# A change to a kernel

A Trainium2 kernel in raw Bass. Each change is traced through the code before it is run; then its result is given, and at the end why.

## The inputs

From the reference program:

~~~python
kernel_name = 'mk_adj_resnorm_d2_adj_r2_e3c0b6'
_drawn_inputs = setup_inputs
def setup_inputs(seed: int=0):
    np.random.seed(seed)
    _w = jnp.asarray
    def _rec_inputs():
        import jax
        import jax.numpy as jnp
        _gk = jax.random.key(seed)
        x = -0.001003 + 1 * jax.random.normal(jax.random.fold_in(_gk, 1), (6144, 128), jnp.float32)
        _w = (1.0 + jnp.arange(6144, dtype=jnp.float32)) ** (-0.5)
        _w = _w / _w.mean()
        _pij = jnp.clip(0.000325521 * _w[:, None] * _w[None, :], 0.0, 1.0)
        _a = jax.random.uniform(jax.random.fold_in(_gk, 2), (6144, 6144)) < _pij
        adj = _a.astype(jnp.int32)
        return (x, adj)
    x, adj = _rec_inputs()
    def _L0_gnn_setup():
        import jax, jax.numpy as jnp
        import numpy as np
        M = 6144
        N = 6144
        D = 128
        TEMPERATURE = 0.07
        NEG_PAD = jnp.float32(-2 ** 32 + 1)
        key = jax.random.key(seed)
        k1, k2, k3, k4 = jax.random.split(key, 4)
        xx_anchor = jax.random.normal(k1, (M, D), dtype=jnp.float32)
        inp = jax.random.normal(k2, (N, D), dtype=jnp.float32)
        adj = (jax.random.uniform(k3, (M, N)) < 0.002).astype(jnp.int32)
        limit = jnp.sqrt(6.0 / (D + D)).astype(jnp.float32)
        weight = jax.random.uniform(k4, (D, D), minval=-limit, maxval=limit, dtype=jnp.float32)
        return {'xx_anchor': xx_anchor, 'input': inp, 'adj': adj, 'weight': weight}
    _L0_gnn_all = _L0_gnn_setup()
    _L0_gnn_in = {k: v for k, v in _L0_gnn_all.items() if k in ('input', 'weight')}
    del _L0_gnn_all
    def _L1_gnn_setup():
        import jax, jax.numpy as jnp
        import numpy as np
        ALPHA = 0.2
        NEG_BIG = -9000000000000000.0
        key = jax.random.key(seed)
        k1, k2, k3, k4 = jax.random.split(key, 4)
        N, F_IN, F_OUT = (4096, 128, 128)
        h = jax.random.normal(k1, (N, F_IN), dtype=jnp.float32)
        adj = jax.random.randint(k2, (N, N), 0, 2, dtype=jnp.int32)
        W = jax.random.normal(k3, (F_IN, F_OUT), dtype=jnp.float32) * (1.0 / np.sqrt(F_IN))
        a = jax.random.normal(k4, (2 * F_OUT, 1), dtype=jnp.float32) * (1.0 / np.sqrt(2 * F_OUT))
        return {'h': h, 'adj': adj, 'W': W, 'a': a}
    _L1_gnn_all = _L1_gnn_setup()
    _L1_gnn_in = {k: v for k, v in _L1_gnn_all.items() if k in ('W', 'a')}
    del _L1_gnn_all
    return {'x': x, 'adj': adj, 'L0_gnn_input': _L0_gnn_in['input'], 'L0_gnn_weight': _L0_gnn_in['weight'], 'L1_gnn_W': _L1_gnn_in['W'], 'L1_gnn_a': _L1_gnn_in['a']}
def setup_inputs(seed=0):
    import zlib
    import numpy as np
    out = dict(_drawn_inputs(seed))
    spreads = {}
    factors = {}
    for name, (base, spread) in spreads.items():
        noise = np.random.default_rng([zlib.crc32(name.encode()), seed]).standard_normal(out[name].shape)
        drawn = base * np.exp(spread * noise) if base else spread * noise
        out[name] = jnp.asarray(drawn.astype(out[name].dtype))
    for name, factor in factors.items():
        out[name] = (out[name] * factor).astype(out[name].dtype)
    return out
~~~

## The kernel

This version passes the check below. Parts that the changes do not touch are left out, as marked.

~~~python
from contextlib import ExitStack
from math import log
import concourse.bass as bass
from concourse import mybir
P = 128
W_SC = 1024
W_GR = 512
W_PC = 2048
SPLIT = 64.0
Q_SPLIT = 4.0
TEMPERATURE = 0.07
ALPHA = 0.2
EPS = 1e-5
P_SCALE = 4096.0
MASKED = -2.0 ** 100
QK_LEAD = 9
MASK_LEAD = 8
EXP_LEAD = 2
RELU_LEAD = (9, 10)
PV_LAG = 2
F32 = mybir.dt.float32
F16 = mybir.dt.float16
BF16 = mybir.dt.bfloat16
I32 = mybir.dt.int32
ALU = mybir.AluOpType
ACT = mybir.ActivationFunctionType
AX_X = mybir.AxisListType.X
def two_layer_graph_attention(nc, x, adj, inp, w0, w1, a, out):
    N, D = x.shape
    TILES = N // P
    CH = N // W_SC
    GR = N // W_GR
    PC = N // W_PC
    BLK = W_GR // P
    PAIRS = TILES // 2
    S_TOT = TILES * CH
    RING = 2 * CH
    CPP = W_PC // W_SC
    VEC_PIECE = PC - 1
    POOL_L0 = TILES * (PC - 1)
    CHAIN = 9
    OUT_TAKEN = 5
    assert D == P and TILES % 2 == 0
    with ExitStack() as ctx:
        def sb(name, shape, dt):
            return ctx.enter_context(nc.sbuf_tensor(name, shape, dt))
        def sem(name):
            return ctx.enter_context(nc.semaphore(name))
        adj_ring = sb("adj_ring", [P, PC, W_PC], I32)
        mask_ring = sb("mask_ring", [P, PC, W_PC], BF16)
        y = sb("y", [P, RING * W_SC], F32)
        keys = sb("keys", [P, N], F32)
        val = sb("val", [P, TILES, 2 * D], F16)
        qx = sb("qx", [P, TILES, D], F32)
# ... lines 55 to 58 left out
        w1_sb = sb("w1_sb", [P, D + 1], F32)
# ... lines 60 to 64 left out
        f1 = sb("f1", [P, TILES], F32)
# ... lines 66 to 76 left out
        row_var = sb("row_var", [P, TILES], F32)
        var = sb("var", [P, TILES], F32)
        std = sb("std", [P, TILES], F32)
        rstd = sb("rstd", [P, TILES], F32)
        ps_s = ctx.enter_context(nc.psum_tensor("ps_s", [P, 2, W_SC], F32))
        ps_t = ctx.enter_context(nc.psum_tensor("ps_t", [P, 2, W_GR], F32))
        ps_o = ctx.enter_context(nc.psum_tensor("ps_o", [P, 2, W_GR], F32))
        in_landed = [sem(f"inp_landed{i}") for i in range(4)]
        x_landed = [sem(f"x_landed{i}") for i in range(4)]
        w0_landed = sem("w0_landed")
        w1_landed = sem("w1_and_a_landed")
        ident_ready = sem("ident_ready")
# ... lines 89 to 98 left out
        adj_landed = [sem(f"adj_landed{i}") for i in range(PC)]
        mask_pool = sem("mask_ready_from_pool")
        mask_vec = sem("mask_ready_from_vector")
# ... lines 102 to 109 left out
        bit_ready = sem("no_edge_bit_ready")
# ... lines 111 to 116 left out
        chain = sem("row_chain")
        var_ready = sem("variance_ready")
        std_ready = sem("std_ready")
        rstd_ready = sem("rstd_ready")
        rows_ready = sem("rows_normalised")
        x1t_t = sem("rows_transposed")
        x1t_sb = sem("rows_transposed_copied")
        w_prep = sem("weight_prep_product")
        w_copy = sem("weight_prep_copied")
        f1_mm = sem("f1_product_ready")
        f1_ready = sem("f1_ready")
        wh_mm = sem("wh_product_ready")
        wh_hi = sem("wh_high_ready")
        wh_lo = sem("wh_low_ready")
        f2_mm = sem("f2_product_ready")
        f2_sb = sem("f2_copied")
        f2_hi = sem("f2_high_ready")
        f2_lo = sem("f2_low_ready")
        stored = sem("stored")
        kt_hl = keys[:, :].bitcast(F16).rearrange("p (h n) -> p h n", h=2)
        q_hl = qx[:, :, :].bitcast(F16).rearrange("p t (h m) -> p t h m", h=2)
        in_nat = y[:, N:2 * N].rearrange("p (b d) -> p b d", d=D)
        x1t = y[:, N:2 * N]
        xt_tmp = [pt[:, i, :, :].rearrange("p h n -> p (h n)").bitcast(F32) for i in range(2)]
        x_dram = x.rearrange("(b p) d -> p b d", p=P)
        in_dram = inp.rearrange("(b p) d -> p b d", p=P)
        out_dram = out.rearrange("(b p) d -> p b d", p=P)
        adj_dram = adj.rearrange("(t p) (q n) -> t p q n", p=P, n=W_PC)
        QB = TILES // 4
        CB = W_SC // P
        def wait(eng, s, value):
            if not (isinstance(value, int) and value <= 0):
                eng.wait_ge(s, value)
        def y_chunk(c):
            return y[:, (c % RING) * W_SC:(c % RING + 1) * W_SC]
        block = ctx.enter_context(nc.Block())
        @block.sync
        def _(sp):
            def adjacency_piece(layer, u, j):
                done = 2 * u + j // PC
                if layer == 0 and j % PC == VEC_PIECE:
                    wait(sp, mask_vec, done)
                elif layer == 0:
                    wait(sp, mask_pool, (PC - 1) * (done - 1) + j % PC + 1 if not isinstance(u, int) or done else 0)
                elif isinstance(u, int) and done == 0:
                    sp.wait_ge(*((mask_vec, TILES) if j == VEC_PIECE else (mask_pool, POOL_L0)))
                else:
                    sp.wait_ge(mask_pool, POOL_L0 + PC * (done - 1) + j % PC + 1)
                sp.dma_start(adj_ring[:, j % PC, :], adj_dram[2 * u + j // PC, :, j % PC, :]
                             ).then_inc(adj_landed[j % PC], 16)
            def adjacency(layer, u, first=0):
                for j in range(first, 2 * PC):
                    adjacency_piece(layer, u, j)
            def quarter(dst, src, landed, i):
                r = slice(i * QB, (i + 1) * QB)
                sp.dma_start(dst[:, r, :], src[:, r, :]).then_inc(landed[i], 16)
            sp.dma_start(w1_sb[:, 0:D], w1).then_inc(w1_landed, 16)
            for h in range(2):
                sp.dma_start(a_sb[:, h:h + 1], a[h * D:(h + 1) * D, :]).then_inc(w1_landed, 16)
            sp.dma_start(w0_sb[:, :], w0).then_inc(w0_landed, 16)
            quarter(qx, x_dram, x_landed, 0)
            quarter(in_nat, in_dram, in_landed, 0)
            adjacency_piece(0, 0, 0)
            quarter(in_nat, in_dram, in_landed, 1)
            quarter(in_nat, in_dram, in_landed, 2)
            adjacency_piece(0, 0, 1)
            quarter(in_nat, in_dram, in_landed, 3)
            adjacency_piece(0, 0, 2)
            for i in range(1, 4):
                quarter(qx, x_dram, x_landed, i)
            adjacency(0, 0, PC)
            with sp.Fori(1, PAIRS) as u:
                adjacency(0, u)
            adjacency(1, 0)
            with sp.Fori(1, PAIRS) as u:
                adjacency(1, u)
            for i in range(4):
                r = slice(i * QB, (i + 1) * QB)
                sp.wait_ge(rows_ready, 4 + i + 1)
                sp.dma_start(out_dram[:, r, :], qx[:, r, :]).then_inc(stored, 16)
            sp.wait_ge(stored, 64)
        @block.gpsimd
        def _(pool):
            nc.gpsimd.memset(ident[:, :], 0.0).then_inc(ident_ready, 1)
            nc.gpsimd.memset(ones[:, :], 1.0).then_inc(ident_ready, 1)
            pool.wait_ge(ident_ready, 2)
            nc.gpsimd.affine_select(out=ident[:, :], in_=ident[:, :], compare_op=ALU.not_equal, fill=1.0, base=0,
                                    pattern=[[-1, P]], channel_multiplier=1).then_inc(ident_ready, 1)
            pool.wait_ge(ident_ready, 3)
            nc.gpsimd.tensor_scalar(ident_masked[:, :], ident[:, :], MASKED, 0.0, ALU.mult, ALU.add).then_inc(ident_ready, 1)
            nc.gpsimd.memset(part_sum[:, :], 0.0).then_inc(ident_ready, 1)
            pool.wait_ge(ident_ready, 5)
            for part in range(2):
                nc.gpsimd.memset(part_sum[32 * part:32 * part + 1, :], 1.0).then_inc(ident_ready, 1)
                pool.wait_ge(ident_ready, 6 + part)
            def masks(u):
                for j in range(2 * PC):
                    if j % PC == VEC_PIECE:
                        continue
                    t, c = 2 * u + j // PC, j % PC
                    m = mask_ring[:, c, :]
                    pool.wait_ge(adj_landed[c], 16 * (t + 1))
                    wait(pool, masked_ready, CH * (t - 1) + CPP * (c + 1))
                    pool.sem_inc(pool_gate, 1)
                    nc.gpsimd.tensor_scalar(m, adj_ring[:, c, :], 0.0, None, ALU.is_le).then_inc(bit_ready, 1)
                    pool.wait_ge(bit_ready, (PC - 1) * t + c + 1)
                    pool.sem_inc(pool_gate, 1)
                    nc.gpsimd.tensor_scalar(m, m, MASKED, 0.0, ALU.mult, ALU.add).then_inc(mask_pool, 1)
            def bits(u):
                for j in range(2 * PC):
                    t, c = 2 * u + j // PC, j % PC
                    pool.wait_ge(adj_landed[c], 16 * (TILES + t + 1))
                    if isinstance(u, int) and t == 0:
                        pool.wait_ge(masked_ready, S_TOT - CH + CPP * (c + 1))
                    else:
                        pool.wait_ge(scores_ready, S_TOT + CH * (t - 1) + CPP * (c + 1))
                    pool.sem_inc(pool_gate, 1)
                    nc.gpsimd.tensor_scalar(mask_ring[:, c, :], adj_ring[:, c, :], 0.0, None, ALU.is_le
                                            ).then_inc(mask_pool, 1)
            masks(0)
            with pool.Fori(1, PAIRS) as u:
                masks(u)
            bits(0)
            with pool.Fori(1, PAIRS) as u:
                bits(u)
        @block.tensor
        def _(pe):
            def four_transposes(dst, src, g):
                for b in range(BLK):
                    last = nc.tensor.transpose(dst[:, b * P:(b + 1) * P], src[:, g * W_GR + b * P:g * W_GR + (b + 1) * P],
                                               ident[:, :])
                return last
# ... lines 249 to 260 left out
            def logit_half(n, i, h, tile):
                bank = ps_s[:, i % 2, h * W_GR:(h + 1) * W_GR]
                c = i % CH
                cols = slice(c * W_SC + h * W_GR, c * W_SC + (h + 1) * W_GR)
                piece, at = c // CPP, (c % CPP) * W_SC + h * W_GR
                if h == 0:
                    pe.wait_ge(masked_ready, n - 1)
                    pe.wait_ge(mask_pool, POOL_L0 + (tile - TILES) * PC + piece + 1)
                nc.tensor.matmul(bank, ident_masked[:, :], mask_ring[:, piece, at:at + W_GR], start=True, stop=False)
                last = nc.tensor.matmul(bank, part_sum[:, :], f2_parts[:, cols], start=False, stop=True)
                if h == 1:
                    last.then_inc(scores_ready, 1)
# ... lines 273 to 282 left out
            def body(layer, u, first, last):
                s0, k0 = layer * S_TOT + RING * u, 2 * (layer * S_TOT + RING * u)
                for i in range(RING):
                    for h in range(2):
                        if not (last and i + QK_LEAD >= RING):
                            ahead = qk_half if layer == 0 else logit_half
                            ahead(s0 + i + QK_LEAD, i + QK_LEAD, h, layer * TILES + 2 * u + (i + QK_LEAD) // CH)
                        g = 2 * i + h
                        pe.wait_ge(exp_ready, s0 + i + 1)
                        wait(pe, lo_ready, k0 + g - 1)
                        four_transposes(ps_t[:, g % 2, :], y[:, :], g).then_inc(transposed, 1)
                        if not (first and g < PV_LAG):
                            j = (g - PV_LAG) % (2 * GR)
                            if j % GR == 0:
                                wait(pe, chain, CHAIN * (layer * TILES + 2 * u + (g - PV_LAG) // GR - 2) + OUT_TAKEN)
                            value_product(k0 + g - PV_LAG, j)
            pe.wait_ge(ident_ready, 3)
            pe.wait_ge(w1_landed, 48)
            nc.tensor.transpose(ps_s[:, 0, 0:P], w1_sb[:, 0:D], ident[:, :]).then_inc(w_prep, 1)
            pe.wait_ge(w_copy, 1)
            nc.tensor.matmul(ps_s[:, 0, W_GR:W_GR + 2], w1t[:, :], a_sb[:, :], start=True, stop=True).then_inc(w_prep, 1)
            x_flat = qx[:, :, :].rearrange("p t d -> p (t d)")
            def x_transposes(g):
                pe.wait_ge(x_landed[g * BLK // QB], 16)
                wait(pe, xt_sb, g)
                four_transposes(ps_o[:, 0, :], x_flat, g).then_inc(xt_t, 1)
            def query_product(g):
                pe.wait_ge(xt_sb, g + 1)
                if g >= 3:
                    pe.wait_ge(q_lo, g - 1)
                bank = ps_o[:, 1, :] if g == 0 else ps_t[:, g % 2, :]
                nc.tensor.matmul(bank, w0_sb[:, :], xt_tmp[g % 2], start=True, stop=True).then_inc(q_mm, 1)
            pe.wait_ge(w0_landed, 16)
            x_transposes(0)
# ... lines 317 to 342 left out
            body(0, PAIRS - 1, False, True)
            for j in range(2 * GR - PV_LAG, 2 * GR):
                value_product(2 * S_TOT - 2 * GR + j, j)
            for g in range(GR):
                pe.wait_ge(rows_ready, g * BLK // QB + 1)
                if g >= 2:
                    pe.wait_ge(x1t_sb, g - 1)
                four_transposes(ps_t[:, g % 2, :], x_flat, g).then_inc(x1t_t, 1)
                pe.wait_ge(x1t_sb, g + 1)
                if g >= 2:
                    pe.wait_ge(f2_sb, g - 1)
                nc.tensor.matmul(ps_o[:, g % 2, :], wa2[:, :], x1t[:, g * W_GR:(g + 1) * W_GR],
                                 start=True, stop=True).then_inc(f2_mm, 1)
                for t in range(g * BLK, (g + 1) * BLK):
                    last = nc.tensor.matmul(ps_s[:, 1, W_GR + t:W_GR + t + 1], x1t[:, t * P:(t + 1) * P], w1_sb[:, D:D + 1],
                                            start=t == 0, stop=t == TILES - 1)
            last.then_inc(f1_mm, 1)
            pe.wait_ge(ident_ready, 7)
            pe.wait_ge(f1_ready, 1)
            for g in range(GR):
                n, h = g // 2, g % 2
                if h == 0:
                    pe.wait_ge(f2_lo, -(-(n + 1) * W_SC // (N // 4)))
                logit_half(S_TOT + n, n, h, TILES)
                if g >= 2:
                    pe.wait_ge(wh_lo, g - 1)
                else:
                    pe.wait_ge(f2_sb, GR)
                for b in range(BLK):
                    t = g * BLK + b
                    last = nc.tensor.matmul(ps_o[:, g % 2, b * D:(b + 1) * D], x1t[:, t * P:(t + 1) * P], w1_sb[:, 0:D],
                                            start=b == 0, stop=b == BLK - 1)
                last.then_inc(wh_mm, 1)
            for n in range(CH, QK_LEAD):
                for h in range(2):
                    logit_half(S_TOT + n, n, h, TILES + n // CH)
            pe.wait_ge(wh_lo, GR)
            body(1, 0, True, False)
            with pe.Fori(1, PAIRS - 1) as u:
                body(1, u, False, False)
# ... lines 383 to 386 left out
        def _(act):
            act.wait_ge(w_prep, 1)
            nc.scalar.activation(w1t[:, :], ps_s[:, 0, 0:P], ACT.Copy).then_inc(w_copy, 1)
            def x_copy(g):
                act.wait_ge(xt_t, g + 1)
                wait(act, q_mm, g - 1)
                nc.scalar.activation(xt_tmp[g % 2], ps_o[:, 0, :], ACT.Copy).then_inc(xt_sb, 1)
            def query_high(g):
                act.wait_ge(q_mm, g + 1)
                bank = ps_o[:, 1, :] if g == 0 else ps_t[:, g % 2, :]
                nc.scalar.activation(q_hl[:, g * BLK:(g + 1) * BLK, 0, :], bank.rearrange("p (t m) -> p t m", m=P),
                                     ACT.Copy, scale=Q_SPLIT / TEMPERATURE).then_inc(q_hi, 1)
# ... lines 399 to 408 left out
            def high(k, i):
                act.wait_ge(transposed, k + 1)
                wait(act, pv_done, k - 3)
                nc.scalar.activation(pt[:, i % 4, 0, :], ps_t[:, i % 2, :], ACT.Copy).then_inc(hi_ready, 1)
            def exponential(layer, n, i, tile):
                slot = (i // CH) % 2
                if i % CH == 0:
                    act.wait_ge(rowmax_ready, tile + 1)
                    nc.scalar.activation(ebias[:, slot:slot + 1], rowmax[:, slot:slot + 1], ACT.Copy, bias=log(P_SCALE),
                                         scale=-1.0 / (SPLIT * Q_SPLIT) if layer == 0 else -1.0).then_inc(ebias_ready, 1)
                    act.wait_ge(ebias_ready, tile + 1)
                nc.scalar.activation(y_chunk(i), y_chunk(i), ACT.Exp, bias=ebias[:, slot:slot + 1],
                                     scale=1.0 / (SPLIT * Q_SPLIT) if layer == 0 else 1.0,
                                     accum_out=csum[:, slot, i % CH:i % CH + 1]).then_inc(exp_ready, 1)
            def rectify(n, i, tile):
                act.wait_ge(transposed, 2 * (n - RING + 1))
                act.sem_inc(act_gate, 1)
                nc.scalar.activation(y_chunk(i), keys[:, (i % CH) * W_SC:(i % CH + 1) * W_SC], ACT.Relu,
                                     bias=f1[:, bass.ds(tile, 1)]).then_inc(relu_ready[1], 1)
            def residual(tile, slot):
                wait(act, chain, CHAIN * (tile - 2) + OUT_TAKEN)
                act.dma_start(xres[:, slot, :], x_dram[:, bass.ds(tile, 1), :].rearrange("p o d -> p (o d)")
                              ).then_inc(xres_landed[slot], 16)
            def body(layer, u, last):
                s0 = layer * S_TOT + RING * u
                for i in range(RING):
                    high(2 * (s0 + i), 2 * i)
                    if layer == 0 and i % CH == 3:
                        residual(2 * u + i // CH, i // CH)
                    if not (last and i + EXP_LEAD >= RING):
                        exponential(layer, s0 + i + EXP_LEAD, i + EXP_LEAD, layer * TILES + 2 * u + (i + EXP_LEAD) // CH)
                    high(2 * (s0 + i) + 1, 2 * i + 1)
                    r = i + RELU_LEAD[1]
                    if layer == 1 and r % 2 == 1 and not (last and r >= RING):
                        rectify(s0 + r, r, 2 * u + r // CH)
            for g in range(1, GR):
                if g < GR - 1:
                    x_copy(g + 1)
                query_high(g)
            for n in range(EXP_LEAD):
                exponential(0, n, n, 0)
            body(0, 0, False)
            with act.Fori(1, PAIRS - 1) as u:
                body(0, u, False)
            body(0, PAIRS - 1, True)
            def deviation(layer):
                act.wait_ge(var_ready, layer + 1)
                nc.scalar.activation(std[:, :], var[:, :], ACT.Sqrt).then_inc(std_ready, 1)
            deviation(0)
            def f2_copy(g):
                act.wait_ge(f2_mm, g + 1)
                nc.scalar.activation(keys[:, g * W_GR:(g + 1) * W_GR], ps_o[:, g % 2, :], ACT.Copy, scale=1.0 - ALPHA
                                     ).then_inc(f2_sb, 1)
                if (g + 1) % (GR // 4) == 0:
                    act.wait_ge(f2_sb, g + 1)
                    q = slice((g + 1 - GR // 4) * W_GR, (g + 1) * W_GR)
                    nc.scalar.activation(f2_parts[:, q], keys[0:64, q], ACT.Copy, scale=ALPHA / (1.0 - ALPHA)
                                         ).then_inc(f2_hi, 1)
            for g in range(GR):
                act.wait_ge(x1t_t, g + 1)
                nc.scalar.activation(x1t[:, g * W_GR:(g + 1) * W_GR], ps_t[:, g % 2, :], ACT.Copy).then_inc(x1t_sb, 1)
                if g >= 1:
                    f2_copy(g - 1)
            f2_copy(GR - 1)
            act.wait_ge(f1_mm, 1)
            nc.scalar.activation(f1[:, :], ps_s[:, 1, W_GR:W_GR + TILES], ACT.Copy, scale=1.0 - ALPHA).then_inc(f1_ready, 1)
            act.wait_ge(f1_ready, 1)
            for g in range(GR):
                if g % 4 == 0:
                    rectify(S_TOT + g // 2 + 1, g // 2 + 1, 0)
                act.wait_ge(wh_mm, g + 1)
                nc.scalar.activation(val[:, g * BLK:(g + 1) * BLK, 0:D], ps_o[:, g % 2, :].rearrange("p (b d) -> p b d", d=D),
                                     ACT.Copy, scale=SPLIT).then_inc(wh_hi, 1)
            for n in range(CH + 1, RELU_LEAD[1], 2):
                rectify(S_TOT + n, n, n // CH)
            for n in range(EXP_LEAD):
                exponential(1, S_TOT + n, n, TILES)
            body(1, 0, False)
            with act.Fori(1, PAIRS - 1) as u:
                body(1, u, False)
            body(1, PAIRS - 1, True)
            deviation(1)
        @block.vector
        def _(dve):
            dve.wait_ge(w_prep, 2)
            nc.vector.tensor_copy(w1_sb[:, D:D + 1], ps_s[:, 0, W_GR:W_GR + 1])
            nc.vector.tensor_copy(wa_sb[:, :], ps_s[:, 0, W_GR:W_GR + 2]).then_inc(w_copy, 1)
            dve.wait_ge(w_copy, 2)
            dve.wait_ge(ident_ready, 2)
            nc.vector.tensor_scalar(wa2[:, :], ones[:, :], wa_sb[:, 1:2], None, ALU.mult).then_inc(w_copy, 1)
            def query_low(g):
                dve.wait_ge(q_hi, g + 1)
                bank = ps_o[:, 1, :] if g == 0 else ps_t[:, g % 2, :]
                nc.vector.scalar_tensor_tensor(
                    out=q_hl[:, g * BLK:(g + 1) * BLK, 1, :], in0=bank.rearrange("p (t m) -> p t m", m=P),
                    scalar=Q_SPLIT / TEMPERATURE, in1=q_hl[:, g * BLK:(g + 1) * BLK, 0, :], op0=ALU.mult,
                    op1=ALU.subtract).then_inc(q_lo, 1)
            def key_low(g):
                dve.wait_ge(kt_hi, g + 1)
                nc.vector.scalar_tensor_tensor(out=kt_hl[:, 1, g * W_GR:(g + 1) * W_GR], in0=ps_t[:, g % 2, :], scalar=SPLIT,
                                               in1=kt_hl[:, 0, g * W_GR:(g + 1) * W_GR], op0=ALU.mult,
                                               op1=ALU.subtract).then_inc(kt_lo, 1)
            def value_low(c):
                dve.wait_ge(vhi_ready, c + 1)
# ... lines 513 to 516 left out
            def mask_chunk(layer, n, i, tile):
                c, slot, piece = i % CH, (i // CH) % 2, (i % CH) // CPP
                m = mask_ring[:, piece, (c % CPP) * W_SC:(c % CPP + 1) * W_SC]
                dve.wait_ge(scores_ready, n + 1)
                if layer == 0:
                    if piece == VEC_PIECE:
                        dve.wait_ge(mask_vec, tile + 1)
                    elif c % CPP == 0:
                        dve.wait_ge(mask_pool, tile * (PC - 1) + piece + 1)
                    wait(dve, transposed, 2 * (n - RING + 1))
                    add = m
                else:
                    dve.wait_ge(relu_ready[i % 2], RING // 2 * (tile - TILES - i // CH) // 2 + i // 2 + 1)
                    add = y_chunk(i)
                dve.sem_inc(vec_gate, 1)
                nc.vector.tensor_tensor_reduce(out=y_chunk(i), in0=ps_s[:, i % 2, :], in1=add, scale=1.0, scalar=-3.0e38,
                                               op0=ALU.add, op1=ALU.max, accum_out=cmax[:, slot, c:c + 1]
                                               ).then_inc(masked_ready, 1)
                if c == CH - 1:
                    dve.wait_ge(masked_ready, n + 1)
                    nc.vector.reduce_max(rowmax[:, slot:slot + 1], cmax[:, slot, :], AX_X).then_inc(rowmax_ready, 1)
            def mask_piece(tile):
                dve.wait_ge(adj_landed[VEC_PIECE], 16 * (tile + 1))
                wait(dve, masked_ready, CH * tile)
                nc.vector.tensor_scalar(mask_ring[:, VEC_PIECE, :], adj_ring[:, VEC_PIECE, :], 0.0, MASKED, ALU.is_le,
                                        ALU.mult).then_inc(mask_vec, 1)
            def rectify(n, i, tile):
                dve.wait_ge(transposed, 2 * (n - RING + 1))
                nc.vector.tensor_scalar(y_chunk(i), keys[:, (i % CH) * W_SC:(i % CH + 1) * W_SC], f1[:, bass.ds(tile, 1)],
                                        0.0, ALU.add, ALU.max).then_inc(relu_ready[0], 1)
            def low(k, i):
                dve.wait_ge(hi_ready, k + 1)
                nc.vector.tensor_tensor(pt[:, i % 4, 1, :], ps_t[:, i % 2, :], pt[:, i % 4, 0, :], ALU.subtract
                                        ).then_inc(lo_ready, 1)
            def rows(layer, t, slot, part):
                at = layer * TILES + t
                dve.wait_ge(*((exp_ready, CH * (at + 1)) if part == 0 else (chain, CHAIN * at + part)))
                row = qx[:, bass.ds(t, 1), :].rearrange("p o d -> p (o d)")
                if part == 0:
# ... lines 556 to 578 left out
            def body(layer, u, first, last):
                s0, t0 = layer * S_TOT + RING * u, layer * TILES + 2 * u
                for i in range(RING):
                    if not (last and i + MASK_LEAD >= RING):
                        if layer == 0 and (i + MASK_LEAD) % CH == 1:
                            mask_piece(2 * u + (i + MASK_LEAD) // CH)
                        mask_chunk(layer, s0 + i + MASK_LEAD, i + MASK_LEAD, t0 + (i + MASK_LEAD) // CH)
                    low(2 * (s0 + i), 2 * i)
                    r = i + RELU_LEAD[0]
                    if layer == 1 and r % 2 == 0 and not (last and r >= RING):
                        rectify(s0 + r, r, 2 * u + r // CH)
                    if not (first and i < CH) and 1 <= i % CH <= 4:
                        for part in (2 * (i % CH) - 2, 2 * (i % CH) - 1):
                            rows(layer, 2 * u + i // CH - 1, (i // CH + 1) % 2, part)
                            if part % 2 == 0:
                                low(2 * (s0 + i) + 1, 2 * i + 1)
                    else:
                        low(2 * (s0 + i) + 1, 2 * i + 1)
            def normalise(layer):
                dve.wait_ge(chain, CHAIN * TILES * (layer + 1))
                nc.vector.tensor_scalar(var[:, :], row_var[:, :], EPS, None, ALU.add).then_inc(var_ready, 1)
                dve.wait_ge(std_ready, layer + 1)
                nc.vector.reciprocal(rstd[:, :], std[:, :]).then_inc(rstd_ready, 1)
                dve.wait_ge(rstd_ready, layer + 1)
                for i in range(4):
                    r = slice(i * QB, (i + 1) * QB)
                    nc.vector.tensor_tensor(qx[:, r, :], qx[:, r, :], rstd[:, r].unsqueeze(2).to_broadcast([P, QB, D]),
                                            ALU.mult).then_inc(rows_ready, 1)
            def start_chunk(n):
                if n == CH - 2 or n == CH + 1:
                    mask_piece(n // CH)
                mask_chunk(0, n, n, n // CH)
            query_low(0)
            for g in range(GR):
# ... lines 613 to 625 left out
            with dve.Fori(1, PAIRS - 1) as u:
                body(0, u, False, False)
            body(0, PAIRS - 1, False, True)
            for part in range(CHAIN - 1):
                rows(0, TILES - 1, 1, part)
            normalise(0)
            for q in range(4):
                dve.wait_ge(f2_hi, q + 1)
                c = slice(q * (N // 4), (q + 1) * (N // 4))
                nc.vector.scalar_tensor_tensor(out=f2_parts[32:64, c], in0=keys[32:64, c], scalar=ALPHA / (1.0 - ALPHA),
                                               in1=f2_parts[32:64, c], op0=ALU.mult, op1=ALU.subtract).then_inc(f2_lo, 1)
            dve.wait_ge(f1_ready, 1)
            for n in range(0, CH, 2):
                rectify(S_TOT + n, n, 0)
            for g in range(GR):
                dve.wait_ge(wh_hi, g + 1)
                v = val[:, g * BLK:(g + 1) * BLK, :]
                nc.vector.scalar_tensor_tensor(out=v[:, :, D:2 * D], in0=ps_o[:, g % 2, :].rearrange("p (b d) -> p b d", d=D),
                                               scalar=SPLIT, in1=v[:, :, 0:D], op0=ALU.mult, op1=ALU.subtract
                                               ).then_inc(wh_lo, 1)
                if g % 2 == 1:
                    mask_chunk(1, S_TOT + g // 2, g // 2, TILES)
            for n in range(CH, RELU_LEAD[0], 2):
                rectify(S_TOT + n, n, n // CH)
# ... lines 650 to 652 left out
            with dve.Fori(1, PAIRS - 1) as u:
                body(1, u, False, False)
            body(1, PAIRS - 1, False, True)
            for part in range(CHAIN - 1):
                rows(1, TILES - 1, 1, part)
            normalise(1)
_INS = ['x', 'adj', 'L0_gnn_input', 'L0_gnn_weight', 'L1_gnn_W', 'L1_gnn_a']
def kernel(**inputs):
    import numpy as _np
# ... lines 662 to 666 left out
    for name in _INS:
        arr = _np.ascontiguousarray(inputs[name])
        arrays[f"in_{name}_dram"] = arr
        args.append(nc.dram_tensor(f"in_{name}_dram", arr.shape, _mybir.dt.from_np(arr.dtype), kind="ExternalInput").ap())
    shape = inputs['x'].shape
    out = nc.dram_tensor("out_0_dram", shape, _mybir.dt.from_np(_np.dtype('float32')), kind="ExternalOutput").ap()
# ... lines 673 to 676 left out
~~~

## The check

Each version is built for the chip and then run in the instruction-level simulator with its race detector on. The run must end, and the outputs must be finite and agree with the reference within bounds. A version can fail by a data race, a semaphore race, a deadlock, NaN or inf, wrong values, a read of memory that it has not written, or a refusal by the build. The simulator fills memory that was never written with NaN and refuses most reads of bytes that still belong to an earlier tile.

## Change 1, to the kernel above

~~~diff
--- before.py
+++ after.py
@@ -37,7 +37,10 @@
     RING = 2 * CH
     CPP = W_PC // W_SC
     VEC_PIECE = PC - 1
-    POOL_L0 = TILES * (PC - 1)
+    POOL_L0 = (TILES - 1) * (PC - 1)
+    EARLY, EARLY_PARTS = TILES - 4, 4
+    EARLY_STEP = 5
+    X_PARTS = (0, 4, 24, TILES)
     CHAIN = 9
     OUT_TAKEN = 5
     assert D == P and TILES % 2 == 0
@@ -82,7 +85,7 @@
         ps_t = ctx.enter_context(nc.psum_tensor("ps_t", [P, 2, W_GR], F32))
         ps_o = ctx.enter_context(nc.psum_tensor("ps_o", [P, 2, W_GR], F32))
         in_landed = [sem(f"inp_landed{i}") for i in range(4)]
-        x_landed = [sem(f"x_landed{i}") for i in range(4)]
+        x_landed = [sem(f"x_landed{i}") for i in range(3)]
         w0_landed = sem("w0_landed")
         w1_landed = sem("w1_and_a_landed")
         ident_ready = sem("ident_ready")
@@ -123,7 +126,6 @@
         x1t_sb = sem("rows_transposed_copied")
         w_prep = sem("weight_prep_product")
         w_copy = sem("weight_prep_copied")
-        f1_mm = sem("f1_product_ready")
         f1_ready = sem("f1_ready")
         wh_mm = sem("wh_product_ready")
         wh_hi = sem("wh_high_ready")
@@ -144,6 +146,10 @@
         adj_dram = adj.rearrange("(t p) (q n) -> t p q n", p=P, n=W_PC)
         QB = TILES // 4
         CB = W_SC // P
+        WHB = 3
+        WHG = TILES // WHB
+        EP = EARLY // EARLY_PARTS
+        row_parts = [slice(i * EP, (i + 1) * EP) for i in range(EARLY_PARTS)] + [slice(EARLY, TILES)]
         def wait(eng, s, value):
             if not (isinstance(value, int) and value <= 0):
                 eng.wait_ge(s, value)
@@ -154,12 +160,16 @@
         def _(sp):
             def adjacency_piece(layer, u, j):
                 done = 2 * u + j // PC
-                if layer == 0 and j % PC == VEC_PIECE:
-                    wait(sp, mask_vec, done)
+                if layer == 0 and isinstance(done, int) and done == 0:
+                    pass
+                elif layer == 0 and j % PC == VEC_PIECE:
+                    sp.wait_ge(mask_vec, PC + done - 1)
+                elif layer == 0 and isinstance(done, int) and done == 1:
+                    sp.wait_ge(mask_vec, j % PC + 1)
                 elif layer == 0:
-                    wait(sp, mask_pool, (PC - 1) * (done - 1) + j % PC + 1 if not isinstance(u, int) or done else 0)
+                    sp.wait_ge(mask_pool, (PC - 1) * (done - 2) + j % PC + 1)
                 elif isinstance(u, int) and done == 0:
-                    sp.wait_ge(*((mask_vec, TILES) if j == VEC_PIECE else (mask_pool, POOL_L0)))
+                    sp.wait_ge(*((mask_vec, PC + TILES - 1) if j == VEC_PIECE else (mask_pool, POOL_L0)))
                 else:
                     sp.wait_ge(mask_pool, POOL_L0 + PC * (done - 1) + j % PC + 1)
                 sp.dma_start(adj_ring[:, j % PC, :], adj_dram[2 * u + j // PC, :, j % PC, :]
@@ -167,34 +177,36 @@
             def adjacency(layer, u, first=0):
                 for j in range(first, 2 * PC):
                     adjacency_piece(layer, u, j)
-            def quarter(dst, src, landed, i):
+            def quarter(i):
                 r = slice(i * QB, (i + 1) * QB)
-                sp.dma_start(dst[:, r, :], src[:, r, :]).then_inc(landed[i], 16)
+                sp.dma_start(in_nat[:, r, :], in_dram[:, r, :]).then_inc(in_landed[i], 16)
+            def x_part(i):
+                r = slice(X_PARTS[i], X_PARTS[i + 1])
+                sp.dma_start(qx[:, r, :], x_dram[:, r, :]).then_inc(x_landed[i], 16)
             sp.dma_start(w1_sb[:, 0:D], w1).then_inc(w1_landed, 16)
             for h in range(2):
                 sp.dma_start(a_sb[:, h:h + 1], a[h * D:(h + 1) * D, :]).then_inc(w1_landed, 16)
             sp.dma_start(w0_sb[:, :], w0).then_inc(w0_landed, 16)
-            quarter(qx, x_dram, x_landed, 0)
-            quarter(in_nat, in_dram, in_landed, 0)
+            x_part(0)
+            quarter(0)
             adjacency_piece(0, 0, 0)
-            quarter(in_nat, in_dram, in_landed, 1)
-            quarter(in_nat, in_dram, in_landed, 2)
+            quarter(1)
             adjacency_piece(0, 0, 1)
-            quarter(in_nat, in_dram, in_landed, 3)
+            quarter(2)
+            quarter(3)
             adjacency_piece(0, 0, 2)
-            for i in range(1, 4):
-                quarter(qx, x_dram, x_landed, i)
+            x_part(1)
+            x_part(2)
             adjacency(0, 0, PC)
             with sp.Fori(1, PAIRS) as u:
                 adjacency(0, u)
             adjacency(1, 0)
             with sp.Fori(1, PAIRS) as u:
                 adjacency(1, u)
-            for i in range(4):
-                r = slice(i * QB, (i + 1) * QB)
-                sp.wait_ge(rows_ready, 4 + i + 1)
+            for i, r in enumerate(row_parts):
+                sp.wait_ge(rows_ready, len(row_parts) + i + 1)
                 sp.dma_start(out_dram[:, r, :], qx[:, r, :]).then_inc(stored, 16)
-            sp.wait_ge(stored, 64)
+            sp.wait_ge(stored, 16 * len(row_parts))
         @block.gpsimd
         def _(pool):
             nc.gpsimd.memset(ident[:, :], 0.0).then_inc(ident_ready, 1)
@@ -211,7 +223,7 @@
                 pool.wait_ge(ident_ready, 6 + part)
             def masks(u):
                 for j in range(2 * PC):
-                    if j % PC == VEC_PIECE:
+                    if j % PC == VEC_PIECE or (isinstance(u, int) and j < PC):
                         continue
                     t, c = 2 * u + j // PC, j % PC
                     m = mask_ring[:, c, :]
@@ -219,7 +231,7 @@
                     wait(pool, masked_ready, CH * (t - 1) + CPP * (c + 1))
                     pool.sem_inc(pool_gate, 1)
                     nc.gpsimd.tensor_scalar(m, adj_ring[:, c, :], 0.0, None, ALU.is_le).then_inc(bit_ready, 1)
-                    pool.wait_ge(bit_ready, (PC - 1) * t + c + 1)
+                    pool.wait_ge(bit_ready, (PC - 1) * (t - 1) + c + 1)
                     pool.sem_inc(pool_gate, 1)
                     nc.gpsimd.tensor_scalar(m, m, MASKED, 0.0, ALU.mult, ALU.add).then_inc(mask_pool, 1)
             def bits(u):
@@ -303,7 +315,7 @@
             nc.tensor.matmul(ps_s[:, 0, W_GR:W_GR + 2], w1t[:, :], a_sb[:, :], start=True, stop=True).then_inc(w_prep, 1)
             x_flat = qx[:, :, :].rearrange("p t d -> p (t d)")
             def x_transposes(g):
-                pe.wait_ge(x_landed[g * BLK // QB], 16)
+                pe.wait_ge(x_landed[sum(g * BLK >= b for b in X_PARTS[1:])], 16)
                 wait(pe, xt_sb, g)
                 four_transposes(ps_o[:, 0, :], x_flat, g).then_inc(xt_t, 1)
             def query_product(g):
@@ -343,40 +355,42 @@
             body(0, PAIRS - 1, False, True)
             for j in range(2 * GR - PV_LAG, 2 * GR):
                 value_product(2 * S_TOT - 2 * GR + j, j)
-            for g in range(GR):
-                pe.wait_ge(rows_ready, g * BLK // QB + 1)
+            def row_transposes(g):
+                pe.wait_ge(rows_ready, (g + 1) * BLK // EP + 1 if (g + 1) * BLK < EARLY else
+                           EARLY_PARTS + ((g + 1) * BLK > EARLY))
                 if g >= 2:
                     pe.wait_ge(x1t_sb, g - 1)
                 four_transposes(ps_t[:, g % 2, :], x_flat, g).then_inc(x1t_t, 1)
+            def wh_product(g):
+                if g >= 2:
+                    pe.wait_ge(wh_lo, g - 1)
+                for b in range(WHB):
+                    t = g * WHB + b
+                    last = nc.tensor.matmul(ps_o[:, g % 2, b * (D + 1):(b + 1) * (D + 1)], x1t[:, t * P:(t + 1) * P],
+                                            w1_sb[:, :], start=b == 0, stop=b == WHB - 1)
+                last.then_inc(wh_mm, 1)
+            row_transposes(0)
+            for g in range(GR):
+                if g < GR - 1:
+                    row_transposes(g + 1)
                 pe.wait_ge(x1t_sb, g + 1)
                 if g >= 2:
                     pe.wait_ge(f2_sb, g - 1)
                 nc.tensor.matmul(ps_o[:, g % 2, :], wa2[:, :], x1t[:, g * W_GR:(g + 1) * W_GR],
                                  start=True, stop=True).then_inc(f2_mm, 1)
-                for t in range(g * BLK, (g + 1) * BLK):
-                    last = nc.tensor.matmul(ps_s[:, 1, W_GR + t:W_GR + t + 1], x1t[:, t * P:(t + 1) * P], w1_sb[:, D:D + 1],
-                                            start=t == 0, stop=t == TILES - 1)
-            last.then_inc(f1_mm, 1)
             pe.wait_ge(ident_ready, 7)
-            pe.wait_ge(f1_ready, 1)
-            for g in range(GR):
-                n, h = g // 2, g % 2
-                if h == 0:
-                    pe.wait_ge(f2_lo, -(-(n + 1) * W_SC // (N // 4)))
-                logit_half(S_TOT + n, n, h, TILES)
-                if g >= 2:
-                    pe.wait_ge(wh_lo, g - 1)
-                else:
-                    pe.wait_ge(f2_sb, GR)
-                for b in range(BLK):
-                    t = g * BLK + b
-                    last = nc.tensor.matmul(ps_o[:, g % 2, b * D:(b + 1) * D], x1t[:, t * P:(t + 1) * P], w1_sb[:, 0:D],
-                                            start=b == 0, stop=b == BLK - 1)
-                last.then_inc(wh_mm, 1)
+            pe.wait_ge(f2_sb, GR)
+            for g in range(WHG):
+                wh_product(g)
+                if g < GR:
+                    n, h = g // 2, g % 2
+                    if h == 0:
+                        pe.wait_ge(f2_lo, -(-(n + 1) * W_SC // (N // 4)))
+                    logit_half(S_TOT + n, n, h, TILES)
             for n in range(CH, QK_LEAD):
                 for h in range(2):
                     logit_half(S_TOT + n, n, h, TILES + n // CH)
-            pe.wait_ge(wh_lo, GR)
+            pe.wait_ge(wh_lo, WHG)
             body(1, 0, True, False)
             with pe.Fori(1, PAIRS - 1) as u:
                 body(1, u, False, False)
@@ -429,6 +443,10 @@
                 wait(act, chain, CHAIN * (tile - 2) + OUT_TAKEN)
                 act.dma_start(xres[:, slot, :], x_dram[:, bass.ds(tile, 1), :].rearrange("p o d -> p (o d)")
                               ).then_inc(xres_landed[slot], 16)
+            def deviation(part):
+                act.wait_ge(var_ready, part + 1)
+                r = slice(0, EARLY) if part % 2 == 0 else slice(EARLY, TILES)
+                nc.scalar.activation(std[:, r], var[:, r], ACT.Sqrt).then_inc(std_ready, 1)
             def body(layer, u, last):
                 s0 = layer * S_TOT + RING * u
                 for i in range(RING):
@@ -438,6 +456,8 @@
                     if not (last and i + EXP_LEAD >= RING):
                         exponential(layer, s0 + i + EXP_LEAD, i + EXP_LEAD, layer * TILES + 2 * u + (i + EXP_LEAD) // CH)
                     high(2 * (s0 + i) + 1, 2 * i + 1)
+                    if last and i == EARLY_STEP:
+                        deviation(2 * layer)
                     r = i + RELU_LEAD[1]
                     if layer == 1 and r % 2 == 1 and not (last and r >= RING):
                         rectify(s0 + r, r, 2 * u + r // CH)
@@ -445,16 +465,14 @@
                 if g < GR - 1:
                     x_copy(g + 1)
                 query_high(g)
-            for n in range(EXP_LEAD):
-                exponential(0, n, n, 0)
+                if g in (6, 8):
+                    n = (g - 6) // 2
+                    exponential(0, n, n, 0)
             body(0, 0, False)
             with act.Fori(1, PAIRS - 1) as u:
                 body(0, u, False)
             body(0, PAIRS - 1, True)
-            def deviation(layer):
-                act.wait_ge(var_ready, layer + 1)
-                nc.scalar.activation(std[:, :], var[:, :], ACT.Sqrt).then_inc(std_ready, 1)
-            deviation(0)
+            deviation(1)
             def f2_copy(g):
                 act.wait_ge(f2_mm, g + 1)
                 nc.scalar.activation(keys[:, g * W_GR:(g + 1) * W_GR], ps_o[:, g % 2, :], ACT.Copy, scale=1.0 - ALPHA
@@ -470,15 +488,18 @@
                 if g >= 1:
                     f2_copy(g - 1)
             f2_copy(GR - 1)
-            act.wait_ge(f1_mm, 1)
-            nc.scalar.activation(f1[:, :], ps_s[:, 1, W_GR:W_GR + TILES], ACT.Copy, scale=1.0 - ALPHA).then_inc(f1_ready, 1)
-            act.wait_ge(f1_ready, 1)
-            for g in range(GR):
-                if g % 4 == 0:
-                    rectify(S_TOT + g // 2 + 1, g // 2 + 1, 0)
+            for g in range(WHG):
                 act.wait_ge(wh_mm, g + 1)
-                nc.scalar.activation(val[:, g * BLK:(g + 1) * BLK, 0:D], ps_o[:, g % 2, :].rearrange("p (b d) -> p b d", d=D),
-                                     ACT.Copy, scale=SPLIT).then_inc(wh_hi, 1)
+                wh = ps_o[:, g % 2, 0:WHB * (D + 1)].rearrange("p (b d) -> p b d", b=WHB)
+                nc.scalar.activation(f1[:, g * WHB:(g + 1) * WHB], wh[:, :, D], ACT.Copy, scale=1.0 - ALPHA
+                                     ).then_inc(f1_ready, 1)
+                nc.scalar.activation(val[:, g * WHB:(g + 1) * WHB, 0:D], wh[:, :, 0:D], ACT.Copy, scale=SPLIT
+                                     ).then_inc(wh_hi, 1)
+                if g in (0, 2, 6):
+                    n = (0, 2, 6).index(g) * 2 + 1
+                    act.wait_ge(f1_ready, 1)
+                    rectify(S_TOT + n, n, 0)
+            act.wait_ge(f1_ready, WHG)
             for n in range(CH + 1, RELU_LEAD[1], 2):
                 rectify(S_TOT + n, n, n // CH)
             for n in range(EXP_LEAD):
@@ -519,10 +540,12 @@
                 m = mask_ring[:, piece, (c % CPP) * W_SC:(c % CPP + 1) * W_SC]
                 dve.wait_ge(scores_ready, n + 1)
                 if layer == 0:
-                    if piece == VEC_PIECE:
-                        dve.wait_ge(mask_vec, tile + 1)
+                    if isinstance(tile, int) and tile == 0:
+                        dve.wait_ge(mask_vec, piece + 1)
+                    elif piece == VEC_PIECE:
+                        dve.wait_ge(mask_vec, PC + tile)
                     elif c % CPP == 0:
-                        dve.wait_ge(mask_pool, tile * (PC - 1) + piece + 1)
+                        dve.wait_ge(mask_pool, (tile - 1) * (PC - 1) + piece + 1)
                     wait(dve, transposed, 2 * (n - RING + 1))
                     add = m
                 else:
@@ -535,10 +558,10 @@
                 if c == CH - 1:
                     dve.wait_ge(masked_ready, n + 1)
                     nc.vector.reduce_max(rowmax[:, slot:slot + 1], cmax[:, slot, :], AX_X).then_inc(rowmax_ready, 1)
-            def mask_piece(tile):
-                dve.wait_ge(adj_landed[VEC_PIECE], 16 * (tile + 1))
+            def mask_piece(tile, piece=VEC_PIECE):
+                dve.wait_ge(adj_landed[piece], 16 * (tile + 1))
                 wait(dve, masked_ready, CH * tile)
-                nc.vector.tensor_scalar(mask_ring[:, VEC_PIECE, :], adj_ring[:, VEC_PIECE, :], 0.0, MASKED, ALU.is_le,
+                nc.vector.tensor_scalar(mask_ring[:, piece, :], adj_ring[:, piece, :], 0.0, MASKED, ALU.is_le,
                                         ALU.mult).then_inc(mask_vec, 1)
             def rectify(n, i, tile):
                 dve.wait_ge(transposed, 2 * (n - RING + 1))
@@ -594,19 +617,37 @@
                                 low(2 * (s0 + i) + 1, 2 * i + 1)
                     else:
                         low(2 * (s0 + i) + 1, 2 * i + 1)
-            def normalise(layer):
-                dve.wait_ge(chain, CHAIN * TILES * (layer + 1))
-                nc.vector.tensor_scalar(var[:, :], row_var[:, :], EPS, None, ALU.add).then_inc(var_ready, 1)
-                dve.wait_ge(std_ready, layer + 1)
-                nc.vector.reciprocal(rstd[:, :], std[:, :]).then_inc(rstd_ready, 1)
-                dve.wait_ge(rstd_ready, layer + 1)
-                for i in range(4):
-                    r = slice(i * QB, (i + 1) * QB)
-                    nc.vector.tensor_tensor(qx[:, r, :], qx[:, r, :], rstd[:, r].unsqueeze(2).to_broadcast([P, QB, D]),
-                                            ALU.mult).then_inc(rows_ready, 1)
+                    if last and i == EARLY_STEP:
+                        variance(2 * layer)
+                    elif last and i == EARLY_STEP + 1:
+                        inverse_deviation(2 * layer)
+                    if last and EARLY_STEP < i <= EARLY_STEP + EARLY_PARTS:
+                        normalise(2 * layer, i - EARLY_STEP - 1)
+            def variance(part):
+                r = slice(0, EARLY) if part % 2 == 0 else slice(EARLY, TILES)
+                dve.wait_ge(chain, CHAIN * (part // 2 * TILES + r.stop))
+                nc.vector.tensor_scalar(var[:, r], row_var[:, r], EPS, None, ALU.add).then_inc(var_ready, 1)
+            def inverse_deviation(part):
+                r = slice(0, EARLY) if part % 2 == 0 else slice(EARLY, TILES)
+                dve.wait_ge(std_ready, part + 1)
+                nc.vector.reciprocal(rstd[:, r], std[:, r]).then_inc(rstd_ready, 1)
+            def normalise(part, i):
+                r = row_parts[i]
+                dve.wait_ge(rstd_ready, part + 1)
+                nc.vector.tensor_tensor(qx[:, r, :], qx[:, r, :],
+                                        rstd[:, r].unsqueeze(2).to_broadcast([P, r.stop - r.start, D]),
+                                        ALU.mult).then_inc(rows_ready, 1)
+            def last_rows(layer):
+                for part in range(CHAIN - 1):
+                    rows(layer, TILES - 1, 1, part)
+                variance(2 * layer + 1)
+                inverse_deviation(2 * layer + 1)
+                normalise(2 * layer + 1, EARLY_PARTS)
             def start_chunk(n):
-                if n == CH - 2 or n == CH + 1:
-                    mask_piece(n // CH)
+                if n < CH and n % CPP == 0:
+                    mask_piece(0, n // CPP)
+                elif n == CH + 1:
+                    mask_piece(1)
                 mask_chunk(0, n, n, n // CH)
             query_low(0)
             for g in range(GR):
@@ -626,9 +667,7 @@
             with dve.Fori(1, PAIRS - 1) as u:
                 body(0, u, False, False)
             body(0, PAIRS - 1, False, True)
-            for part in range(CHAIN - 1):
-                rows(0, TILES - 1, 1, part)
-            normalise(0)
+            last_rows(0)
             for q in range(4):
                 dve.wait_ge(f2_hi, q + 1)
                 c = slice(q * (N // 4), (q + 1) * (N // 4))
@@ -637,13 +676,13 @@
             dve.wait_ge(f1_ready, 1)
             for n in range(0, CH, 2):
                 rectify(S_TOT + n, n, 0)
-            for g in range(GR):
+            for g in range(WHG):
                 dve.wait_ge(wh_hi, g + 1)
-                v = val[:, g * BLK:(g + 1) * BLK, :]
-                nc.vector.scalar_tensor_tensor(out=v[:, :, D:2 * D], in0=ps_o[:, g % 2, :].rearrange("p (b d) -> p b d", d=D),
-                                               scalar=SPLIT, in1=v[:, :, 0:D], op0=ALU.mult, op1=ALU.subtract
-                                               ).then_inc(wh_lo, 1)
-                if g % 2 == 1:
+                wh = ps_o[:, g % 2, 0:WHB * (D + 1)].rearrange("p (b d) -> p b d", b=WHB)
+                v = val[:, g * WHB:(g + 1) * WHB, :]
+                nc.vector.scalar_tensor_tensor(out=v[:, :, D:2 * D], in0=wh[:, :, 0:D], scalar=SPLIT, in1=v[:, :, 0:D],
+                                               op0=ALU.mult, op1=ALU.subtract).then_inc(wh_lo, 1)
+                if g % 2 == 1 and g < GR:
                     mask_chunk(1, S_TOT + g // 2, g // 2, TILES)
             for n in range(CH, RELU_LEAD[0], 2):
                 rectify(S_TOT + n, n, n // CH)
@@ -653,9 +692,7 @@
             with dve.Fori(1, PAIRS - 1) as u:
                 body(1, u, False, False)
             body(1, PAIRS - 1, False, True)
-            for part in range(CHAIN - 1):
-                rows(1, TILES - 1, 1, part)
-            normalise(1)
+            last_rows(1)
 _INS = ['x', 'adj', 'L0_gnn_input', 'L0_gnn_weight', 'L1_gnn_W', 'L1_gnn_a']
 def kernel(**inputs):
     import numpy as _np
~~~

### Trace

**Step 1. The hunks, in order.**
- Constants: TILES=48, CH=6, GR=12, PC=3, CPP=2, RING=12, S_TOT=288. `POOL_L0` goes from 96 to 94; EARLY=44, EARLY_PARTS=4, EP=11, WHB=3, WHG=16; `row_parts` has five slices.
- Semaphores: `x_landed` has three entries; `f1_mm` is removed.
- Sync: waits for adjacency slots, x in three parts, five output stores.
- Pool: `masks(0)` skips tile 0; the `bit_ready` count shifts.
- PE: x waits, `row_transposes` one group ahead, f1 column folded into `wh_product` (ps_o), 16 groups.
- Act: `deviation(part)`, earlier `exponential`, f1 and val copies from ps_o.
- Vector: tile 0 masks, split variance/normalise, `last_rows`, loop over WHG.

**Step 2. Mask counts.** Does every count still name its producer? Vector's `mask_piece(0, n // CPP)` at n=0,2,4 gives `mask_vec`=1,2,3. Tile 1 at n=7 gives 4 = PC+tile. Tile 47 gives 50, and sync's layer 1 wait is PC+TILES-1=50. Pool starts at t=1, so tile 1 gives `mask_pool` 1,2; `(tile - 1) * (PC - 1) + piece + 1` is 1 for piece 0. Tile 47 ends at 94=POOL_L0. `bit_ready` for t=1 is 1,2. The counts agree.

**Step 3. Ring reuse.** Sync refills adj_ring piece 0 for done=1 after `mask_vec`>=1, when vector has read tile 0. For done=2 it waits `mask_pool`>=1, which follows the first pass over adj_ring and the second. Piece 2 for done=1 waits 3. Pool's first write at t=1, c=0 waits `masked_ready`>=2, so tile 0's chunks 0 and 1 are consumed. Each adjacency DMA is issued only after its predecessor's semaphore was waited for, so no two in flight share a count. Ordered.

**Step 4. The x loads.** `sum(g*BLK >= b ...)` gives index 0 for g=0, 1 for g=1..5 (tiles 4..23), 2 for g=6..11 (tiles 24..47). Every index has one DMA of 16. The hidden lines would only call the function.

**Step 5. Early exponentials.** Act at g=6 waits `rowmax_ready`>=1, which needs all six chunks of tile 0. Could PE or vector first need a later `x_copy`? The interleaving in PE's lines 317 to 342 and vector's 613 to 625 is left out. The target y_chunk(0), y_chunk(1) lies outside `in_nat`, so there is no data conflict. The ordering cannot be settled from the print, and no printed line shows a cycle.

**Step 6. Early variance in the last body.** u=23. Vector has finished rows of tile 45 at i=4, so `chain`>=9*44=396 holds at i=5. `var_ready` becomes 1. Act at i=5 has already issued both `high` calls vector needs, then waits 1. Vector's demand of `std_ready`>=1 at i=6 is met by that Sqrt. `mask_chunk` stopped at i=3, so no loop arises. Layer 1 uses parts 2 and 3: chain 9*92 and 9*96, var/std/rstd counts 3 and 4. No deadlock.

**Step 7. What normalise touches.** i=6..9 gives parts 0..3, tiles 0..43. Vector rows at i=7..10 touch tile 46, and PE's remaining queries are later tiles. The `rstd` slices are disjoint. `rows_ready` reaches 4, then 5 after `last_rows`. Layer 1 gives 6..10, matching sync's `len(row_parts) + i + 1`; `stored` needs 80 from five stores.

**Step 8. Row transposes.** g=0: 1; g=1: 8//11+1=1; g=2 (tiles 8..11): 2; g=5 (20..23): 3; g=9 (36..39): 4; g=10 (40..43): 4; g=11: 5. Each covers its highest tile.

**Step 9. Removed ordering through rows_ready.** Formerly the first `rows_ready` implied all rows were finished. It now arrives at i=6. Can `f2` at g=0 or g=1 overwrite ps_o while rows of tile 46 or 47 still read it? The matmul waits `x1t_sb`>=g+1. Act's first x1t copy stands after `deviation(1)`, which waits `var_ready`>=2. Vector raises that only after `chain`>=432, all rows done. That line closes ps_o. For ps_t, `row_transposes(0)` follows the last value products on PE. Their operands are the pt high and low of those groups; their waits are in the left-out value_product. y[:, N:2N] is rewritten by act only after `x1t_t`, past the layer 0 transposes in PE's program order.

**Step 10. The transposition pipeline.** PE at g issues transposes g+1, waiting `x1t_sb`>=g. Act's copy g needs `x1t_t`>=g+1, already issued at g-1. `f2_copy(g-1)` needs `f2_mm`>=g, also produced at g-1. PE's `f2_sb`>=g-1 is met by act's iteration g-1. It advances.

**Step 11. wh_product in PSUM.** Outputs start at columns 0, 129, 258 and end at 387, inside 512. b=0 starts and clears the bank's bits; b=1,2 find clear bits on disjoint columns and overwrite, an idiom the Trainium skill's PSUM page allows. `w1_sb[:, D]` was filled by vector at the start. `f2_sb`>=12 precedes group 0. Reads by act are fp32, stride 129, legal.

**Step 12. Bank reuse and f1.** Group g+2 waits `wh_lo`>=g+1, after vector's read, which waits `wh_hi`. The f1 copy stands before the val copy on act's strict FIFO, so `wh_hi` follows it too. Act and vector rectify of tile 0 wait `f1_ready`>=1, covering f1[0:3]. Later tiles wait `f1_ready`>=16 on act; vector has `wh_hi`>=16, behind every f1 copy.

**Step 13. Cycle test of layer 1's start.** Vector g=1 masks chunk 0, whose scores PE issues at g=1. Chunk 1 (g=3) needs act's rectify at g=0; chunk 3 (g=7) act's at g=2; chunk 5 (g=11) act's at g=6. PE's logit n=5 at g=10 needs `masked_ready` 292, given at vector g=7. `wh_product(12)` needs `wh_lo` 11, raised at g=10. No cycle. Rectify of chunks 6 to 9 overwrites x1t only after `wh_mm`>=16 or `wh_hi`>=16, so x1t's readers are finished.

**Step 14. Weighing.** No printed line yields a fault. The riskiest access is PE's f2 write into ps_o beside the last rows, closed by `deviation(1)` preceding the x1t copies. What remains is the hidden interleaving around the early exponentials, where a deadlock would be the failure. The forecast is that the version passes.

Verdict before the run: it passes the check (chance of passing: 83 in 100).

### Result

The version failed with a data race.

~~~text
RaceCondition: Single-core race (core 0)
WRITE(var) without proper synchronization with prior op READ(var) which is Activation instruction #2123, but this WRITE is only synchronized with Activation instructions through #2122.
Prior Instruction I-4868 : ACT Activation wait:S[variance_ready]>=2 out=[dt.float32@std_set+44:[[48, 128], [1, 4]]] in=[dt.float32@var_set+44:[[48, 128], [1, 4]], 0, 1, 0] func=ActivationFunctionType.Sqrt  update:S[std_ready]++1
Current Instruction I-6385 : DVE TensorScalarPtr wait:S[row_chain]>=864 out=[dt.float32@var_set+44:[[48, 128], [1, 4]]] in=[dt.float32@row_var_set+44:[[48, 128], [1, 4]], 0.00001] op0=AluOpType.add reverse0=False op1=AluOpType.bypass reverse1=False apply_transpose=False is_tensor_scalar_addr=False is_scalar_tensor_tensor=False is_tensor_tensor_scan=False negate_second_output=False  update:S[variance_ready]++1
~~~

## Trying a fix

The message sets a DVE write of `var[:, 44:48]`, waiting `row_chain`>=864, against an ACT Sqrt reading the same columns (#2123), which waits `variance_ready`>=2. 864 is 9*96, so the write is `variance(3)`, from `last_rows(1)`. The change calls `deviation(1)` after layer 0, rightly, but left the old `deviation(1)` after `body(1, PAIRS - 1, True)`. The argument now means a part: this call waits for count 2, reached in layer 0, instead of 4. DVE knows of ACT only through #2122, so the Sqrt may read while the last four variances are written, or before. Step 6 assumed count 4. The repair must make the closing Sqrt wait for part 3; changing its argument supplies that and keeps the split. Calls with parts 0, 1 and 2 are right.

~~~diff
--- before.py
+++ after.py
@@ -509,5 +509,5 @@
                 body(1, u, False)
             body(1, PAIRS - 1, True)
-            deviation(1)
+            deviation(3)
         @block.vector
         def _(dve):
~~~

`deviation(3)` waits `var_ready`>=4, raised by `variance(3)`, and 3 % 2 still selects columns 44 to 47. Its increment brings `std_ready` to 4, which `inverse_deviation(3)` awaits, so there is no cycle. The message stopped the run close to its end; what had not been checked is the last reciprocal, the last product, the last store and the values. A second fault there is possible but none shows, and the row counts reach 10 as sync expects. Chance of passing: 94 in 100.

The patched version passed the check.

The run confirms that `deviation(3)` cures the fault and that counts, stores and values hold in the simulator; the patched version was not run on a chip. It adds no more order than the read needs, since the Sqrt must follow `variance(3)`, and gives up no part of the change: the early variance and the split in parts stay. The patch is one hunk, so the run tested it alone.

## Why change 1 failed

The rule, which comes from the code and which the message confirms, is that where only a reused cumulative semaphore orders an access after work of its own round, the wait must name a count that its own round's increment is needed to reach. Before the change the argument was the layer, so the same printed call waited for layer 1's own increment.

A chip would be harmed too: engines synchronise only through semaphores, by the Trainium skill's architecture page. The early Sqrt also raises `std_ready` to 4, so `inverse_deviation(3)` may use layer 0 deviations for tiles 44 to 47.

The trace in hindsight. Step 6 went wrong: "Layer 1 uses parts 2 and 3: chain 9*92 and 9*96, var/std/rstd counts 3 and 4." This was assumed for both engines, but only Vector's `last_rows(1)` gives part 3. Listing every call of the redefined function on Scalar (`deviation(2 * layer)` once in each layer's last body, `deviation(1)` after each) gives parts 0, 1, 2, 1 and shows the gap before any run. The patched version makes them 0, 1, 2, 3. Step 9 used `deviation(1)` correctly, for layer 0 only.

Step 7 is also inaccurate in saying that the remaining queries are of later tiles. `i + QK_LEAD >= RING` stops them after i=2, so none remain at i=6; the conclusion there stands. Step 14's "No printed line yields a fault" is false as well: the printed `deviation(1)` after `body(1, PAIRS - 1, True)` yields it.

To carry over. When a change gives a helper's argument a new meaning, list every call of it on each engine, unchanged lines included, and compute each wait against the semaphore's running count. A value already reached in the first round is satisfied at once in the second and orders nothing of that round.
